# A change to a kernel

A Trainium2 kernel in Tile. Each change is traced through the code before it is run; then its result is given, and at the end why.

## The inputs

From the reference program:

~~~python
kernel_name = 'mk_prb_d4_jaxref_r8_529f4b'
~~~

The reference program's inputs, by name, type and shape:

~~~text
L0_attn_x: float32 [2, 1024, 128]
L0_attn_Wq: float32 [8, 128, 128]
L0_attn_bq: float32 [8, 128]
L0_attn_Wk: float32 [8, 128, 128]
L0_attn_bk: float32 [8, 128]
L0_attn_Wv: float32 [8, 128, 128]
L0_attn_bv: float32 [8, 128]
L0_attn_Wo: float32 [8, 128, 128]
L0_attn_bo: float32 [8, 128]
L0_attn_ln1_s: float32 [8, 128]
L0_attn_ln1_b: float32 [8, 128]
L0_attn_Wf1: float32 [8, 128, 512]
L0_attn_bf1: float32 [8, 512]
L0_attn_Wf2: float32 [8, 512, 128]
L0_attn_bf2: float32 [8, 128]
L0_attn_ln2_s: float32 [8, 128]
L0_attn_ln2_b: float32 [8, 128]
L0_ffn_in_proj_w: float32 [384, 128]
L0_ffn_in_proj_b: float32 [384]
L0_ffn_out_proj_w: float32 [128, 128]
L0_ffn_out_proj_b: float32 [128]
L0_ffn_ln1_g: float32 [128]
L0_ffn_ln1_b: float32 [128]
L0_ffn_ln2_g: float32 [128]
L0_ffn_ln2_b: float32 [128]
L0_ffn_w_group: float32 [128, 4]
L0_ffn_b_group: float32 [4]
L0_ffn_w_expert: float32 [4, 128, 2]
L0_ffn_b_expert: float32 [4, 2]
L0_ffn_w1: float32 [8, 128, 256]
L0_ffn_b1: float32 [8, 256]
L0_ffn_w2: float32 [8, 256, 128]
L0_ffn_b2: float32 [8, 128]
L1_attn_Wq: float32 [128, 128]
L1_attn_Wk: float32 [128, 128]
L1_attn_Wv: float32 [128, 128]
L1_attn_Wf: float32 [128, 256]
L1_attn_g_norm_w: float32 [32]
L1_attn_Wo: float32 [128, 128]
L1_ffn_gate_w: float32 [8, 128]
L1_ffn_W1: float32 [8, 128, 128]
L1_ffn_b1: float32 [8, 128]
L1_ffn_W2: float32 [8, 128, 128]
L1_ffn_b2: float32 [8, 128]
L2_attn_W_in: float32 [128, 512]
L2_attn_conv_w: float32 [256, 1, 4]
L2_attn_conv_b: float32 [256]
L2_attn_W_x: float32 [256, 33]
L2_attn_W_dt: float32 [1, 256]
L2_attn_b_dt: float32 [256]
L2_attn_A_log: float32 [256, 16]
L2_attn_D_param: float32 [256]
L2_attn_W_out: float32 [256, 128]
L2_ffn_gate_w: float32 [14, 128]
L2_ffn_w1: float32 [14, 128, 256]
L2_ffn_b1: float32 [14, 256]
L2_ffn_w2: float32 [14, 256, 128]
L2_ffn_b2: float32 [14, 128]
L3_attn_Wq: float32 [128, 128]
L3_attn_bq: float32 [128]
L3_attn_Wk: float32 [128, 128]
L3_attn_bk: float32 [128]
L3_attn_Wv: float32 [128, 128]
L3_attn_bv: float32 [128]
L3_attn_Wo: float32 [128, 128]
L3_attn_bo: float32 [128]
L3_ffn_w_gate: float32 [352, 128]
L3_ffn_w_up: float32 [352, 128]
L3_ffn_w_down: float32 [128, 352]
~~~

## The kernel

This version passes the check below. Parts that the changes do not touch are left out, as marked.

~~~python
import math
from contextlib import ExitStack
import concourse.bass as bass
import concourse.tile as tile
from concourse import mybir
from concourse._compat import with_exitstack
from concourse.masks import make_identity
F32 = mybir.dt.float32
BF16 = mybir.dt.bfloat16
I32 = mybir.dt.int32
AF = mybir.ActivationFunctionType
ALU = mybir.AluOpType
AX = mybir.AxisListType
PSUM = bass.MemoryType.PSUM
P = 128
B = 2
S = 1024
T = B * S
D = 128
NT = T // P
NTB = S // P
CH = 512
# ... lines 23 to 25 left out
L0_NHEAD = 16
L0_E, L0_EF = 8, 256
L1_H, L1_K, L1_M = 4, 32, 64
# ... lines 29 to 35 left out
def mm(c, out, lhsT, rhs, start=True, stop=True):
    c.nc.tensor.matmul(out, lhsT, rhs, start=start, stop=stop)
def mm_wide(c, out, lhsT, rhs, start=True, stop=True):
    n = rhs.shape[-1]
    for o in range(0, n, CH):
        e = min(n, o + CH)
        mm(c, out[:, o:e], lhsT, rhs[:, o:e], start, stop)
def tt(c, out, a, b, op):
    c.nc.vector.tensor_tensor(out, a, b, op)
def bcast_last(ap, n):
    shape = list(ap.shape)
    return ap.unsqueeze(len(shape)).to_broadcast(shape + [n])
# ... lines 48 to 75 stand in the diff
        ("ln2_s", "L0_attn_ln2_s", 8), ("ln2_b", "L0_attn_ln2_b", 8), ("bf1", "L0_attn_bf1", 32),
        ("m_ln1_g", "L0_ffn_ln1_g", 1), ("m_ln1_b", "L0_ffn_ln1_b", 1), ("m_ln2_g", "L0_ffn_ln2_g", 1),
        ("m_ln2_b", "L0_ffn_ln2_b", 1), ("m_ob", "L0_ffn_out_proj_b", 1),
        ("l3_bq", "L3_attn_bq", 1), ("l3_bk", "L3_attn_bk", 1),
# ... lines 80 to 115 stand in the diff
    mm_wide(c, xc, c.cen_w, r)
    sq = sb.tile([P, n], F32, tag=tags[0], name=f"{tag}_sq")
    nc.scalar.activation(sq, xc, AF.Square)
    var = ps.tile([P, n], F32, tag="mm", name=f"{tag}_var")
    mm_wide(c, var, c.mean_w, sq)
    fac = sb.tile([P, n], F32, tag=tags[1], name=f"{tag}_fac")
    nc.scalar.activation(fac, var, AF.Ln, bias=c.eps[eps])
    nc.scalar.activation(fac, fac, AF.Exp, scale=-0.5)
    if g is None:
        tt(c, out, fac, xc, ALU.mult)
        return
    nc.vector.scalar_tensor_tensor(out, xc, g, fac, ALU.mult, ALU.mult)
    nc.vector.tensor_scalar(out, out, b, None, ALU.add)
def layernorm_all(c, x, out, eps, name):
    tc = c.tc
# ... lines 131 to 150 stand in the diff
        pt = ps.tile([E, CH], F32, tag=tag, name=f"{name}_t{q}")
        for j in range(4):
            c.nc.tensor.transpose(pt[:, j * P : (j + 1) * P], rows[:, 4 * q + j, :], c.ident)
        c.nc.vector.tensor_copy(out[:, q * CH : (q + 1) * CH], pt)
def softmax_last(c, sb, x, name):
    nc = c.nc
    _, A, E = x.shape
    m = sb.tile([P, A], F32, tag=f"{name}_m", name=f"{name}_m")
    nc.vector.tensor_reduce(m, x, AX.X, ALU.max)
    tt(c, x, x, bcast_last(m, E), ALU.subtract)
    nc.scalar.activation(x, x, AF.Exp)
# ... lines 162 to 164 left out
    tt(c, x, x, bcast_last(s, E), ALU.mult)
def first_max(c, sb, x, name):
    nc = c.nc
    _, A, E = x.shape
# ... lines 169 to 171 left out
    tt(c, oh, x, bcast_last(m, E), ALU.is_equal)
# ... lines 173 to 175 left out
    tt(c, oh, oh, bcast_last(first, E), ALU.is_equal)
    return m, oh
def router_logits(c, ps, xT, wr, n, name):
    lg = ps.tile([P, NT, n], F32, tag="lg", name=f"{name}_lg")
    for t in range(NT):
        mm(c, lg[:, t, :], xT[:, t * P : (t + 1) * P], wr)
    return lg
def top_two(c, sb, p, name):
    _, A, E = p.shape
    m1, oh1 = first_max(c, sb, p, f"{name}_1")
    rest = sb.tile([P, A, E], F32, tag=f"{name}_rest", name=f"{name}_rest")
    c.nc.vector.scalar_tensor_tensor(rest, oh1, -4.0, p, ALU.mult, ALU.add)
    m2, oh2 = first_max(c, sb, rest, f"{name}_2")
    return m1, oh1, m2, oh2
def experts(c, sb, ps, acc, xT, w1, w2, b1, combT, F, func, name, after_tiles):
    nc = c.nc
    E, nf = w1.shape[0], F // P
    for e in range(E):
# ... lines 194 to 197 left out
        for ch in range(NCH):
            cs = slice(ch * CH, (ch + 1) * CH)
            wb = ps.tile([P, CH], F32, tag="wb", name=f"{name}_wb_{e}_{ch}")
            mm(c, wb, c.sel[:E, e, :], combT[:, cs])
            for f in range(nf):
                hp = ps.tile([P, CH], F32, tag="hp", name=f"{name}_hp_{e}_{ch}_{f}")
                mm(c, hp, w1t[:, f * P : (f + 1) * P], xT[:, cs])
                h = sb.tile([P, CH], F32, tag="h", name=f"{name}_h_{e}_{ch}_{f}", bufs=3)
                nc.scalar.activation(h, hp, func, bias=b1[:, e * nf + f : e * nf + f + 1])
                tt(c, h, h, wb, ALU.mult)
# ... lines 208 to 218 stand in the diff
def l0_mha(c, w, xT, xnT, r):
    nc, tc = c.nc, c.tc
    HG, HD, NP, NR = 4, 8, 3, 75
    NG = L0_NHEAD // HG
    HT = NTB // 2
    LEAD = 24
    scale = 1.0 / math.sqrt(D // L0_NHEAD)
    with ExitStack() as es:
        wp = es.enter_context(tc.tile_pool(name="mha_w", bufs=1))
        wk = es.enter_context(tc.tile_pool(name="mha_wk", bufs=2))
# ... lines 229 to 240 stand in the diff
            nc.gpsimd.memset(t[:, :, :, HD : HD + 1], 1.0)
            va.append(t)
        qst, kst = [], []
# ... lines 244 to 308 stand in the diff
        def defer(step, fn):
            later.setdefault(step, []).append(fn)
# ... lines 311 to 329 stand in the diff
            mx = maxes[0]
            sc = ps.tile([P, S], F32, tag="mm", name=f"sc{m}")
            mm_wide(c, sc, qst[s % 3][0:72, i, t * P : (t + 1) * P], kst[s % 3][0:72, i, :])
            nc.vector.tensor_reduce(mx[:, t % HT, i : i + 1], sc, AX.X, ALU.max)
            if n % 16 == 15:
                defer(m + 3, lambda: put_max(mx, s, n // 16))
        def put_max(mx, s, h):
            m3 = wk.tile([P, HT, NP, HG], BF16, tag="m3", name=f"m3_{s}_{h}")
            rest = wk.tile([P, HT, HG], F32, tag="mrest", name=f"mrest{s}_{h}")
            nc.vector.tensor_scalar(m3[:, :, 0, :], mx, -1.0, None, ALU.mult)
            nc.vector.scalar_tensor_tensor(rest, mx, -1.0, m3[:, :, 0, :], ALU.mult, ALU.subtract)
            nc.vector.tensor_copy(m3[:, :, 1, :], rest)
            tt(c, m3[:, :, 2, :], rest, m3[:, :, 1, :], ALU.subtract)
            pm = ps.tile([NP * HG, CH], BF16, tag="mm", name=f"pm{s}_{h}")
            for t in range(HT):
                nc.tensor.transpose(pm[:, t * P : (t + 1) * P], m3[:, t].rearrange("p l i -> p (l i)"), ident_b)
            mt = wk.tile([NP * HG, CH], BF16, tag="mt", name=f"mt{s}_{h}")
            nc.scalar.copy(mt, pm)
            for l in range(NP):
# ... lines 349 to 361 stand in the diff
            sums = ps.tile([16, CH], F32, tag="mm", name=f"sums{tag}")
            for g in range(NG):
                mm(c, sums, sums_sel[:, g, :], osb[:, g, cs], g == 0, g == NG - 1)
            rec = wk.tile([16, CH], F32, tag="rec", name=f"rec{tag}")
            nc.scalar.copy(rec, sums)
            flat = wk.tile([P, CH // 8], F32, tag="rflat", name=f"rflat{tag}")
            nc.sync.dma_start(flat, rec.rearrange("h (c x) -> h c x", c=8))
            nc.vector.reciprocal(flat, flat)
            rec2 = wk.tile([16, CH], F32, tag="rec2", name=f"rec2{tag}")
            nc.sync.dma_start(rec2.rearrange("h (c x) -> h c x", c=8), flat)
            def scale_up():
                for g in range(0, NG, 2):
                    rb = ps.tile([P, 2, CH], F32, tag="mm", name=f"rb{tag}_{g}")
                    for k in range(2):
                        mm(c, rb[:, k, :], sums_back[:, g + k].rearrange("p i j -> p (i j)"), rec2)
                    tt(c, osb[:, g : g + 2, cs], osb[:, g : g + 2, cs], rb, ALU.mult)
                defer(step + 10, project)
            def project():
                po = ps.tile([P, CH], F32, tag="mm", name=f"po{tag}")
                for g in range(NG):
                    mm(c, po, woT[:, g, :], osb[:, g, cs], g == 0, g == NG - 1)
# ... lines 383 to 392 stand in the diff
                n = m - LEAD
                if n >= 0:
                    s, k = divmod(n, 32)
                    b, g = divmod(s, NG)
                    h, k = divmod(k, 16)
                    tp, i = divmod(k, HG)
                    cs = slice(h * CH, (h + 1) * CH)
                    if i == 0:
                        exs = []
                        if n % 128 == 0:
                            osb = wk.tile([P, NG, S], F32, tag="osb", name=f"osb{b}", bufs=1)
                    st = ps.tile([P, 2 * CH], F32, tag="mm", name=f"st{n}")
                    for k in range(2):
                        t = 2 * tp + k
                        mm(c, st[:, k * CH : (k + 1) * CH], kst[s % 3][:, i, t * P : (t + 1) * P], qst[s % 3][:, i, cs])
                    ex = wk.tile([P, 2 * CH], F32, tag="ex", name=f"ex{n}", bufs=8)
                    nc.scalar.activation(ex, st, AF.Exp)
                    exs.append(ex)
# ... lines 411 to 423 stand in the diff
def l0_route(c, w, xT, combT):
    nc, tc = c.nc, c.tc
    G, EP = 4, 2
    with tc.tile_pool(name="r0", bufs=1) as sb, tc.tile_pool(name="r0_ps", bufs=1, space=PSUM) as ps:
        wr = sb.tile([P, G + G * EP], F32, tag="wr", name="wr")
        with nc.allow_non_contiguous_dma(reason="a small weight"):
# ... lines 430 to 434 left out
        nc.sync.dma_start(br[:, 0:G], w["L0_ffn_b_group"].partition_broadcast(P))
        nc.sync.dma_start(br[:, G:], w["L0_ffn_b_expert"].rearrange("g e -> (g e)").partition_broadcast(P))
        lg = router_logits(c, ps, xT, wr, G + G * EP, "r0")
        gp = sb.tile([P, NT, G], F32, tag="gp", name="gp")
        tt(c, gp, lg[:, :, 0:G], bcast_mid(br[:, 0:G], NT), ALU.add)
        ep = sb.tile([P, NT, G * EP], F32, tag="ep", name="ep")
        tt(c, ep, lg[:, :, G:], bcast_mid(br[:, G:], NT), ALU.add)
# ... lines 442 to 444 left out
        tmp = sb.tile([P, NT, G * EP], F32, tag="tmp", name="tmp")
        tt(c, tmp.rearrange("p t (g e) -> p (t g) e", e=EP), ep.rearrange("p t (g e) -> p (t g) e", e=EP),
           bcast_last(g_oh.rearrange("p t g -> p (t g)"), EP), ALU.mult)
        esel = sb.tile([P, NT, EP], F32, tag="esel", name="esel")
# ... lines 449 to 451 left out
        tt(c, g_oh, g_oh, bcast_last(g_prob, G), ALU.mult)
        comb = sb.tile([P, NT, G * EP], F32, tag="comb", name="comb")
        cv = comb.rearrange("p t (g e) -> p t g e", e=EP)
        for e in range(EP):
            tt(c, cv[:, :, :, e], g_oh, e_oh[:, :, e : e + 1].to_broadcast([P, NT, G]), ALU.mult)
        transpose_cols(c, ps, combT, comb, "r0")
def l0_moe(c, w, x1, r):
    nc, tc = c.nc, c.tc
    with tc.tile_pool(name="m0", bufs=1) as sb:
# ... lines 461 to 464 left out
        with tc.tile_pool(name="m0_acc", bufs=1, space=PSUM) as pa, tc.tile_pool(name="m0_ps", bufs=2, space=PSUM) as ps:
# ... lines 466 to 468 left out
            def end(ch):
                cs = slice(ch * CH, (ch + 1) * CH)
                mm(c, acc[ch], c.ident, x1[:, cs], False, True)
                nc.vector.tensor_copy(r[:, cs], acc[ch])
            experts(c, sb, ps, acc, x1, w["L0_ffn_w1"], w["L0_ffn_w2"], c.cols["l0_b1"], combT, L0_EF, AF.Relu, "m0", end)
def l0_attn(c, w, xnT, xT):
    nc, tc = c.nc, c.tc
    with tc.tile_pool(name="a0_w", bufs=2) as wp, tc.tile_pool(name="a0", bufs=2) as sb, tc.tile_pool(
        name="a0_y", bufs=2
    ) as yp, tc.tile_pool(name="a0_ps", bufs=4, space=PSUM) as ps:
        y = [xnT[:, b * S : (b + 1) * S] for b in range(B)]
        NF = L0_F // P
        for l in range(L0_LAYERS):
            wqkvo = wp.tile([P, 4, D], F32, tag="wqkvo", name=f"wqkvo{l}")
            for n, key in enumerate(("Wq", "Wk", "Wv", "Wo")):
                nc.sync.dma_start(wqkvo[:, n, :], w[f"L0_attn_{key}"][l])
# ... lines 485 to 488 left out
            def col(key, l=l):
                return c.cols[key][:, l : l + 1]
            def elu1(pq, bias, out, ksum, tag):
                e = sb.tile([P, S], F32, tag="e", name=f"a0_e{tag}")
                nc.scalar.activation(e, pq, AF.Exp, bias=bias)
# ... lines 494 to 498 left out
            for b in range(B):
                tag = f"{l}_{b}"
                pk = ps.tile([P, S], F32, tag="mm", name=f"a0_pk{tag}")
# ... lines 502 to 505 left out
                pv = ps.tile([P, S], F32, tag="mm", name=f"a0_pv{tag}")
                mm_wide(c, pv, wqkvo[:, 2, :], y[b])
                kv = sb.tile([P, 1], F32, tag="kv", name=f"a0_kv{tag}")
                nc.vector.scalar_tensor_tensor(K, pv, col("bv"), K, ALU.add, ALU.mult, accum_out=kv)
                pq = ps.tile([P, S], F32, tag="mm", name=f"a0_pq{tag}")
# ... lines 511 to 521 left out
                pb = ps.tile([P, 1], F32, tag="mm", name=f"a0_pb{tag}")
# ... lines 523 to 530 left out
                pa = ps.tile([P, S], F32, tag="mm", name=f"a0_pa{l}_{b}")
# ... lines 532 to 542 left out
                    ph = ps.tile([P, S], F32, tag="mm", name=f"a0_ph{l}_{b}_{f}")
# ... lines 544 to 547 left out
                pf = ps.tile([P, S], F32, tag="mm", name=f"a0_pf{l}_{b}")
# ... lines 549 to 556 left out
        for b in range(B):
            xb = xT[:, b * S : (b + 1) * S]
            tt(c, xb, xb, y[b], ALU.add)
def layer0(c, w, xT, xnT):
    tc = c.tc
    with tc.tile_pool(name="l0", bufs=1) as sb:
# ... lines 563 to 565 left out
        cols = c.cols
        with tc.tile_pool(name="n0a_sb", bufs=2) as s2, tc.tile_pool(name="n0a_ps", bufs=3, space=PSUM) as ps:
            for b in range(B):
                bs = slice(b * S, (b + 1) * S)
                layernorm(c, s2, ps, r[:, bs], x1[:, bs], S, 1e-5, cols["m_ln1_g"], cols["m_ln1_b"], tag=f"n0a{b}")
        l0_moe(c, w, x1, r)
        with tc.tile_pool(name="n0b_sb", bufs=2) as s2, tc.tile_pool(name="n0b_ps", bufs=3, space=PSUM) as ps:
            for b in range(B):
                bs = slice(b * S, (b + 1) * S)
# ... lines 575 to 577 left out
def l1_gsa_scan(c, w, xnT, oT):
    nc, tc = c.nc, c.tc
    HP = L1_H // 2
    with ExitStack() as es:
        wp = es.enter_context(tc.tile_pool(name="g_w", bufs=1))
        sb = es.enter_context(tc.tile_pool(name="g_sb", bufs=1))
        wk = es.enter_context(tc.tile_pool(name="g_wk", bufs=2))
        ps = es.enter_context(tc.tile_pool(name="g_ps", bufs=2, space=PSUM))
        pa = es.enter_context(tc.tile_pool(name="g_pa", bufs=1, space=PSUM))
        wqkv = wp.tile([P, 3, D], F32, tag="wqkv", name="l1_wqkv")
        for n, key in enumerate(("Wq", "Wk", "Wv")):
# ... lines 589 to 592 left out
        for hp in range(HP):
            rows = slice(64 * hp, 64 * hp + 64)
# ... lines 595 to 606 left out
        for b in range(B):
            xb = xnT[:, b * S : (b + 1) * S]
# ... lines 609 to 611 left out
            for n, dst in enumerate((qT, kT, vT)):
                pq = ps.tile([P, S], F32, tag="bc", name=f"l1_pq{b}_{n}")
# ... lines 614 to 629 left out
            for hp in range(HP):
                rows = slice(64 * hp, 64 * hp + 64)
# ... lines 632 to 659 left out
                for v in range(L1_K):
                    tag = f"{b}_{hp}_{v}"
                    vb = fanned(vT, v, f"l1_vb{tag}")
# ... lines 663 to 671 left out
            sq = sb.tile([P, S], F32, tag="pT", name=f"l1_sq{b}")
# ... lines 673 to 679 left out
            ex = sb.tile([P, NTB, L1_H, L1_K], F32, tag="pr_t", name=f"l1_ex{b}")
# ... lines 681 to 687 left out
def l1_gsa(c, w, xnT, oT):
    nc, tc = c.nc, c.tc
    HM = L1_H * L1_M
    HF = P // 2
    with ExitStack() as es:
        wp = es.enter_context(tc.tile_pool(name="g_w", bufs=1))
        sb = es.enter_context(tc.tile_pool(name="g_sb", bufs=1))
        wk = es.enter_context(tc.tile_pool(name="g_wk", bufs=2))
# ... lines 696 to 729 left out
        with tc.tile_pool(name="g_ps0", bufs=4, space=PSUM) as ps:
# ... lines 731 to 735 left out
                    pq = ps.tile([P, S], F32, tag="mm", name=f"l1_pq{b}_{n}")
# ... lines 737 to 742 left out
                    pk = ps.tile([P, 4, 2, D], F32, tag="mm", name=f"l1_pk{b}_{g}")
# ... lines 744 to 753 left out
                    pz = ps.tile([P, S], F32, tag="mm", name=f"l1_pz{b}_{a}")
# ... lines 755 to 776 left out
            pc = ps.tile([1, 1], F32, tag="mm", name="l1_pc")
# ... lines 778 to 780 left out
        with tc.tile_pool(name="g_ps", bufs=1, space=PSUM) as ps:
# ... lines 782 to 792 left out
                    at = wk.tile([P, L1_H, P], F32, tag="at", name=f"l1_at{tag}")
# ... lines 794 to 819 left out
                    pp = ps.tile([P, 2, P], F32, tag="pp", name=f"l1_pp{tag}")
                    for a in range(2):
                        nc.tensor.transpose(pp[:, a, :], pf[:, a * P : (a + 1) * P], c.ident)
                    pt = wk.tile([P, 2, P], F32, tag="pt", name=f"l1_pt{tag}")
# ... lines 824 to 867 left out
        with tc.tile_pool(name="g_ps1", bufs=2, space=PSUM) as ps:
# ... lines 869 to 872 left out
                ms = ps.tile([P, S], F32, tag="mm", name=f"l1_ms{b}")
# ... lines 874 to 880 left out
def transposed_weight(c, sb, ps, src, name, n=1):
    nc = c.nc
    rows = src.shape[0]
    nat = sb.tile([rows, P], F32, tag=f"{name}_n", name=f"{name}_n")
    nc.sync.dma_start(nat, src)
    pt = ps.tile([P, rows], F32, tag="tw", name=f"{name}_p")
# ... lines 887 to 893 left out
    with tc.tile_pool(name="r1", bufs=1) as sb, tc.tile_pool(name="r1_ps", bufs=1, space=PSUM) as ps:
# ... lines 895 to 913 left out
def layer1(c, w, xT, xnT):
    nc, tc = c.nc, c.tc
    layernorm_all(c, xT, xnT, 1e-5, "n1")
    with tc.tile_pool(name="l1", bufs=1) as sb:
# ... lines 918 to 925 left out
        with tc.tile_pool(name="m1_acc", bufs=1, space=PSUM) as pa, tc.tile_pool(name="m1_ps", bufs=2, space=PSUM) as ps:
# ... lines 927 to 934 left out
def l2_mamba(c, w, xnT, xT):
    nc, tc = c.nc, c.tc
    NH = L2_DI // P
    with ExitStack() as es:
        wp = es.enter_context(tc.tile_pool(name="s_w", bufs=1))
        sb = es.enter_context(tc.tile_pool(name="s_sb", bufs=1))
        wk = es.enter_context(tc.tile_pool(name="s_wk", bufs=2))
        ps = es.enter_context(tc.tile_pool(name="s_ps", bufs=3, space=PSUM))
# ... lines 943 to 960 left out
        for b in range(B):
            xb = xnT[:, b * S : (b + 1) * S]
            xc = sb.tile([P, NH, S], F32, tag="xc", name=f"xc{b}")
            zs = sb.tile([P, NH, S], F32, tag="zs", name=f"zs{b}")
            for a in range(NH):
                px = ps.tile([P, S], F32, tag="mm", name=f"px{b}_{a}")
                mm_wide(c, px, w_in[:, a * P : (a + 1) * P], xb)
                nc.scalar.copy(pre[:, a, PAD:], px)
                pz = ps.tile([P, S], F32, tag="mm", name=f"pz{b}_{a}")
# ... lines 970 to 979 left out
                pr = ps.tile([n, S], F32, tag="mm", name=f"p{key}{b}")
# ... lines 981 to 991 left out
                pd = ps.tile([P, S], F32, tag="mm", name=f"pd{b}_{a}")
# ... lines 993 to 1005 left out
                py = pa.tile([P, S], F32, tag="py", name=f"py{b}_{a}")
# ... lines 1007 to 1010 left out
                    pb = ps.tile([P, S], F32, tag="mm", name=f"pb{tag}")
# ... lines 1012 to 1016 left out
                    pc = ps.tile([P, S], F32, tag="mm", name=f"pc{tag}")
# ... lines 1018 to 1025 left out
            po = ps.tile([P, S], F32, tag="mm", name=f"s_po{b}")
            for k in range(2):
                cs = slice(k * CH, (k + 1) * CH)
# ... lines 1029 to 1032 left out
def l2_route(c, w, xT, combT):
    nc, tc = c.nc, c.tc
    E = L2_E
    with tc.tile_pool(name="r2", bufs=1) as sb, tc.tile_pool(name="r2_ps", bufs=1, space=PSUM) as ps:
# ... lines 1037 to 1052 left out
def layer2(c, w, xT, xnT):
# ... lines 1054 to 1056 left out
    with tc.tile_pool(name="l2", bufs=1) as sb:
# ... lines 1058 to 1061 left out
        with tc.tile_pool(name="m2_acc", bufs=1, space=PSUM) as pa, tc.tile_pool(name="m2_ps", bufs=2, space=PSUM) as ps:
# ... lines 1063 to 1065 left out
            def end(ch):
                cs = slice(ch * CH, (ch + 1) * CH)
# ... lines 1068 to 1072 left out
def l3_attn(c, w, xnT, oT):
    nc, tc = c.nc, c.tc
    scale = D ** -0.5
    with ExitStack() as es:
        wp = es.enter_context(tc.tile_pool(name="t_w", bufs=1))
        sb = es.enter_context(tc.tile_pool(name="t_sb", bufs=1))
        wk = es.enter_context(tc.tile_pool(name="t_wk", bufs=2))
        wT = {}
        with tc.tile_pool(name="t_ps0", bufs=2, space=PSUM) as ps0:
# ... lines 1082 to 1090 left out
        ps = es.enter_context(tc.tile_pool(name="t_ps", bufs=2, space=PSUM))
        pt = es.enter_context(tc.tile_pool(name="t_pt", bufs=1, space=PSUM))
        po = es.enter_context(tc.tile_pool(name="t_po", bufs=2, space=PSUM))
        for b in range(B):
            xb = xnT[:, b * S : (b + 1) * S]
            qT = sb.tile([P, S], F32, tag="qT", name=f"t_q{b}")
            kT = sb.tile([P, S], F32, tag="kT", name=f"t_k{b}")
            for key, dst, bias in (("Wq", qT, "l3_bq"), ("Wk", kT, "l3_bk")):
                pq = ps.tile([P, S], F32, tag="mm", name=f"t_p{key}{b}")
# ... lines 1100 to 1102 left out
            pv = ps.tile([P, NTB, D], F32, tag="mm", name=f"t_pv{b}")
# ... lines 1104 to 1107 left out
            for t in range(NTB):
                n = (t + 1) * P
                sc = ps.tile([P, S], F32, tag="mm", name=f"t_sc{b}_{t}")
# ... lines 1111 to 1124 left out
                tp = pt.tile([P, NTB, P], F32, tag="tp", name=f"t_tp{b}_{t}")
# ... lines 1126 to 1159 left out
def layer3(c, w, xT, xnT, out):
    nc, tc = c.nc, c.tc
    layernorm_all(c, xT, xnT, 1e-5, "n3")
    I = L3_I
    NI = (I + P - 1) // P
    TG = 4
    with tc.tile_pool(name="l3", bufs=1) as sb:
# ... lines 1167 to 1173 left out
        with tc.tile_pool(name="f_ps0", bufs=2, space=PSUM) as ps:
            woT = transposed_weight(c, sb, ps, w["L3_attn_Wo"], "l3_wo")
            with tc.tile_pool(name="f_q0", bufs=1) as qp:
                wn = qp.tile([P, 2 * NI * D + I], F32, tag="wn", name="f_wn")
# ... lines 1178 to 1183 left out
                nc.sync.dma_start(wn[:, 2 * NI * D :], w["L3_ffn_w_down"])
                wq = qp.tile([P, 2 * NI * D + I], F32, tag="wq", name="f_wq")
                fp4(c, qp, wn.rearrange("p (n k) -> p n k", k=16), wq.rearrange("p (n k) -> p n k", k=16), "f_w")
                for n in range(2):
                    tp = ps.tile([P, NI * D], F32, tag="tp", name=f"f_tp{n}")
                    for i in range(NI):
                        o = (n * NI + i) * D
                        nc.tensor.transpose(tp[:, i * D : (i + 1) * D], wq[:, o : o + D], c.ident)
                    nc.vector.tensor_copy(guT[:, n, :], tp[:, :I])
                tp = ps.tile([P, NI * D], F32, tag="tp", name="f_tpd")
                for i in range(NI):
                    k = min(P, I - i * P)
                    o = 2 * NI * D + i * P
                    nc.tensor.transpose(tp[:k, i * D : (i + 1) * D], wq[:, o : o + k], c.ident)
                    nc.vector.tensor_copy(dnT[:k, i, :], tp[:k, i * D : (i + 1) * D])
            with tc.tile_pool(name="f_q1", bufs=1) as qp:
                xt = qp.tile([P, NT, D], F32, tag="xt", name="f_xt")
                for q in range(NT // 4):
                    tp = ps.tile([P, CH], F32, tag="tp", name=f"f_tx{q}")
                    for j in range(4):
                        t = 4 * q + j
                        nc.tensor.transpose(tp[:, j * P : (j + 1) * P], xnT[:, t * P : (t + 1) * P], c.ident)
                    nc.scalar.copy(xt[:, 4 * q : 4 * q + 4, :].rearrange("p t d -> p (t d)"), tp)
                xv = xt.rearrange("p t (n k) -> p (t n) k", k=16)
                fp4(c, qp, xv, xv, "f_x")
                for q in range(NT // 4):
                    tp = ps.tile([P, CH], F32, tag="tp", name=f"f_tq{q}")
                    for j in range(4):
                        nc.tensor.transpose(tp[:, j * P : (j + 1) * P], xt[:, 4 * q + j, :], c.ident)
                    nc.scalar.copy(xqT[:, q * CH : (q + 1) * CH], tp)
        ov = out.rearrange("b (t p) d -> p (b t) d", p=P)
        with tc.tile_pool(name="f", bufs=2) as fp, tc.tile_pool(name="f_ps", bufs=2, space=PSUM) as ps:
            for q in range(NT // TG):
# ... lines 1217 to 1228 left out
                for j in range(TG):
                    t = q * TG + j
                    ts = slice(t * P, (t + 1) * P)
                    tp = ps.tile([P, NI * P], F32, tag="th", name=f"f_th{t}")
                    hT = fp.tile([P, NI, P], F32, tag="hT", name=f"f_hT{t}")
                    for i in range(NI):
                        k = min(P, I - i * P)
                        nc.tensor.transpose(tp[:k, i * P : (i + 1) * P], h[:, j, i * P : i * P + k], c.ident)
                    nc.scalar.copy(hT[:, : NI - 1, :].rearrange("p i t -> p (i t)"), tp[:, : (NI - 1) * P])
                    k = I - (NI - 1) * P
                    nc.scalar.copy(hT[:k, NI - 1, :], tp[:k, (NI - 1) * P :])
                    pf = ps.tile([P, D], F32, tag="pf", name=f"f_pf{t}")
                    mm(c, pf, xT[:, ts], c.ident, True, False)
                    mm(c, pf, oT[:, ts], woT, False, False)
                    mm(c, pf, c.ones[0:1, :], bo, False, False)
# ... lines 1244 to 1246 left out
                    nc.vector.tensor_copy(ot[:, j, :], pf)
                nc.sync.dma_start(ov[:, q * TG : (q + 1) * TG, :], ot)
@with_exitstack
def four_layers(ctx: ExitStack, tc: tile.TileContext, w: dict, out: bass.AP):
    c = Ctx()
    c.nc, c.tc = tc.nc, tc
    xp = ctx.enter_context(tc.tile_pool(name="x", bufs=1))
# ... lines 1254 to 1261 stand in the diff
    layer3(c, w, xT, xnT, out)
_OUTS = [((2, 1024, 128), "float32")]
def kernel(**inputs):
    import numpy as _np
    import concourse.bacc as _bacc
    import concourse.tile as _tile
    from concourse import mybir as _mybir
# ... lines 1269 to 1271 left out
    for name, value in inputs.items():
        a = _np.ascontiguousarray(value)
        arrays[f"in_{name}_dram"] = a
        args[name] = nc.dram_tensor(f"in_{name}_dram", a.shape, _mybir.dt.from_np(a.dtype), kind="ExternalInput").ap()
    outs = []
    for i, (shape, dtype) in enumerate(_OUTS):
        dt = _mybir.dt.from_np(_np.dtype(dtype))
        outs.append(nc.dram_tensor(f"out_{i}_dram", shape, dt, kind="ExternalOutput").ap())
# ... lines 1280 to 1283 left out
~~~

## The check

Each version is built for the chip and then run in the instruction-level simulator with its race detector on. The run must end, and the outputs must be finite and agree with the reference within bounds. A version can fail by a data race, a semaphore race, a deadlock, NaN or inf, wrong values, a read of memory that it has not written, or a refusal by the build. The simulator fills memory that was never written with NaN and refuses most reads of bytes that still belong to an earlier tile. Tile gives a tile its slot at its first write; tiles of one tag take their slots in the order in which the code first writes them, while other ready work may be reordered; a deadlock over slots is found when the kernel is built.

## Change 1, to the kernel above

~~~diff
--- before.py
+++ after.py
@@ -48,28 +48,32 @@
 def bcast_mid(ap, n):
     p, k = ap.shape
     return ap.unsqueeze(1).to_broadcast([p, n, k])
-def setup(c, w):
-    nc, tc, cp, ident = c.nc, c.tc, c.const, c.ident
+def setup(c):
+    nc, cp = c.nc, c.const
+    c.ident = cp.tile([P, P], F32, tag="ident", name="ident")
+    make_identity(nc, c.ident)
+    c.cen_w = cp.tile([P, P], F32, tag="cen_w", name="cen_w")
+    nc.vector.tensor_scalar(c.cen_w, c.ident, -1.0 / D, None, ALU.add)
     c.mean_w = cp.tile([P, P], F32, tag="mean_w", name="mean_w")
     nc.vector.memset(c.mean_w, 1.0 / D)
-    c.cen_w = cp.tile([P, P], F32, tag="cen_w", name="cen_w")
-    nc.vector.tensor_scalar(c.cen_w, ident, -1.0 / D, None, ALU.add)
-    c.tiny = cp.tile([P, 1], F32, tag="tiny", name="tiny")
-    nc.vector.memset(c.tiny, 1e-30)
-    c.ones = cp.tile([P, P], F32, tag="ones", name="ones")
-    nc.vector.memset(c.ones, 1.0)
-    c.ones_row = cp.tile([1, CH], F32, tag="ones_row", name="ones_row")
-    nc.vector.memset(c.ones_row, 1.0)
     c.eps = {}
     for n, v in enumerate((1e-5, 1e-6)):
         t = cp.tile([P, 1], F32, tag=f"eps{n}", name=f"eps{n}")
         nc.vector.memset(t, v)
         c.eps[v] = t
+def setup_rest(c):
+    nc, cp = c.nc, c.const
+    c.tiny = cp.tile([P, 1], F32, tag="tiny", name="tiny")
+    nc.gpsimd.memset(c.tiny, 1e-30)
+    c.ones = cp.tile([P, P], F32, tag="ones", name="ones")
+    nc.gpsimd.memset(c.ones, 1.0)
     c.sel = cp.tile([16, 16, P], F32, tag="sel", name="sel")
-    nc.vector.tensor_copy(c.sel, bcast_last(ident[0:16, 0:16], P))
+    nc.gpsimd.tensor_copy(c.sel, bcast_last(c.ident[0:16, 0:16], P))
     c.iota = cp.tile([P, 16], F32, tag="iota", name="iota")
     for e in range(16):
         nc.gpsimd.memset(c.iota[:, e : e + 1], float(e))
+def load_rows(c, w, sb):
+    nc, cp = c.nc, c.const
     rows1 = [
         ("bq", "L0_attn_bq", 8), ("bk", "L0_attn_bk", 8), ("bv", "L0_attn_bv", 8), ("bo", "L0_attn_bo", 8),
         ("ln1_s", "L0_attn_ln1_s", 8), ("ln1_b", "L0_attn_ln1_b", 8), ("bf2", "L0_attn_bf2", 8),
@@ -80,36 +84,36 @@
         ("conv_b", "L2_attn_conv_b", 2), ("b_dt", "L2_attn_b_dt", 2), ("D", "L2_attn_D_param", 2),
         ("l1_b1", "L1_ffn_b1", 8), ("gnorm", None, 1),
     ]
-    rows2 = [("l0_b1", "L0_ffn_b1", 16), ("l2_b1", "L2_ffn_b1", 28), ("m_ib", "L0_ffn_in_proj_b", 3)]
+    rows2 = [("l0_b1", "L0_ffn_b1", 16), ("l2_b1", "L2_ffn_b1", 28)]
     c.cols = {}
-    with tc.tile_pool(name="rows", bufs=1) as rp, tc.tile_pool(name="rows_ps", bufs=1, space=PSUM) as pp:
-        for n, rows in enumerate((rows1, rows2)):
-            total = sum(r[2] for r in rows)
-            rt = rp.tile([total, P], F32, tag=f"rows{n}", name=f"rows{n}")
-            at = 0
-            for i, (key, src, k) in enumerate(rows):
-                eng = nc.sync if i % 2 else nc.scalar
-                if src is None:
-                    for h in range(L1_H):
-                        eng.dma_start(rt[at : at + 1, h * 32 : (h + 1) * 32], w["L1_attn_g_norm_w"].unsqueeze(0))
-                elif len(w[src].shape) == 1:
-                    eng.dma_start(rt[at : at + k, :], w[src].rearrange("(a p) -> a p", p=P))
-                elif w[src].shape[1] == P:
-                    eng.dma_start(rt[at : at + k, :], w[src])
-                else:
-                    m = w[src].shape[1] // P
-                    v = w[src].rearrange("l (a p) -> l a p", p=P)
-                    for l in range(w[src].shape[0]):
-                        eng.dma_start(rt[at + l * m : at + (l + 1) * m, :], v[l])
-                at += k
-            ps = pp.tile([P, total], F32, tag=f"rows_ps{n}", name=f"rows_ps{n}")
-            nc.tensor.transpose(ps, rt, ident[:total, :total])
+    loaded = []
+    for n, rows in enumerate((rows1, rows2)):
+        total = sum(r[2] for r in rows)
+        rt = sb.tile([total, P], F32, tag=f"rows{n}", name=f"rows{n}")
+        loaded.append((rt, rows, total))
+        at = 0
+        for key, src, k in rows:
+            if src is None:
+                for h in range(L1_H):
+                    nc.sync.dma_start(rt[at : at + 1, h * 32 : (h + 1) * 32], w["L1_attn_g_norm_w"].unsqueeze(0))
+            elif len(w[src].shape) == 1:
+                nc.sync.dma_start(rt[at : at + k, :], w[src].rearrange("(a p) -> a p", p=P))
+            elif w[src].shape[1] == P:
+                nc.sync.dma_start(rt[at : at + k, :], w[src])
+            else:
+                nc.sync.dma_start(rt[at : at + k, :], w[src].rearrange("l (a p) -> (l a) p", p=P))
+            at += k
+    def turn(ps):
+        for n, (rt, rows, total) in enumerate(loaded):
+            pt = ps.tile([P, total], F32, tag="mm", name=f"rows_ps{n}")
+            nc.tensor.transpose(pt, rt, c.ident[:total, :total])
             ct = cp.tile([P, total], F32, tag=f"cols{n}", name=f"cols{n}")
-            nc.vector.tensor_copy(ct, ps)
+            nc.vector.tensor_copy(ct, pt)
             at = 0
             for key, _, k in rows:
                 c.cols[key] = ct[:, at : at + k]
                 at += k
+    return turn
 def layernorm(c, sb, ps, r, out, n, eps, g=None, b=None, tag="ln", tags=("ln_sq", "ln_fac")):
     nc = c.nc
     xc = ps.tile([P, n], F32, tag="mm", name=f"{tag}_xc")
@@ -131,20 +135,6 @@
     with tc.tile_pool(name=f"{name}_sb", bufs=2) as sb, tc.tile_pool(name=f"{name}_ps", bufs=3, space=PSUM) as ps:
         for b in range(B):
             layernorm(c, sb, ps, x[:, b * S : (b + 1) * S], out[:, b * S : (b + 1) * S], S, eps, tag=f"{name}{b}")
-def load_x(c, x_dram, xT):
-    nc, tc = c.nc, c.tc
-    with tc.tile_pool(name="ld", bufs=1) as sb, tc.tile_pool(name="ld_ps", bufs=2, space=PSUM) as ps:
-        xt = sb.tile([P, NT, D], F32, tag="xt", name="xt")
-        src = x_dram.rearrange("b (t p) d -> p (b t) d", p=P)
-        for q in range(4):
-            (nc.scalar if q % 2 else nc.sync).dma_start(xt[:, 4 * q : 4 * q + 4, :], src[:, 4 * q : 4 * q + 4, :])
-        ident = c.ident = c.const.tile([P, P], F32, tag="ident", name="ident")
-        make_identity(nc, ident)
-        for q in range(4):
-            pt = ps.tile([P, CH], F32, tag="pt", name=f"pt{q}")
-            for j in range(4):
-                nc.tensor.transpose(pt[:, j * P : (j + 1) * P], xt[:, 4 * q + j, :], c.ident)
-            nc.vector.tensor_copy(xT[:, q * CH : (q + 1) * CH], pt)
 def transpose_cols(c, ps, out, rows, name, tag="tr"):
     E = rows.shape[2]
     for q in range(NT // 4):
@@ -208,11 +198,11 @@
                 mm(c, acc[ch], w2t[:, f, :], h, start=False, stop=False)
     for ch in range(NCH):
         after_tiles(ch)
-def split3(c, wk, x, out, name, bufs=2):
+def split3(c, wk, x, out, name, bufs=2, rtag="split_r", p=P):
     nc = c.nc
     n = x.shape[-1]
     nc.scalar.copy(out[:, 0, :], x)
-    rest = wk.tile([P, n], F32, tag="split_r", name=f"{name}_r", bufs=bufs)
+    rest = wk.tile([p, n], F32, tag=rtag, name=f"{name}_r", bufs=bufs)
     tt(c, rest, x, out[:, 0, :], ALU.subtract)
     nc.scalar.copy(out[:, 1, :], rest)
     tt(c, out[:, 2, :], rest, out[:, 1, :], ALU.subtract)
@@ -229,12 +219,16 @@
         dp = es.enter_context(tc.tile_pool(name="mha_d", bufs=1, space=bass.MemoryType.DRAM))
         ps = es.enter_context(tc.tile_pool(name="mha_ps", bufs=3, space=PSUM))
         pav = es.enter_context(tc.tile_pool(name="mha_av", bufs=1, space=PSUM))
-        wn = wk.tile([P, 3, D], F32, tag="ex", name="wn", bufs=8)
-        nc.sync.dma_start(wn, w["L0_ffn_in_proj_w"].rearrange("(a p) d -> p a d", p=P))
-        won = wk.tile([P, D], F32, tag="ex", name="won", bufs=8)
-        nc.sync.dma_start(won, w["L0_ffn_out_proj_w"])
-        vb = wp.tile([P, D], F32, tag="vb", name="vb")
-        nc.sync.dma_start(vb, w["L0_ffn_in_proj_b"][2 * D : 3 * D].partition_broadcast(P))
+        xt = wp.tile([P, NT, D], F32, tag="xt", name="xt")
+        src = w["L0_attn_x"].rearrange("b (t p) d -> p (b t) d", p=P)
+        for q in range(4):
+            (nc.scalar if q % 2 else nc.sync).dma_start(xt[:, 4 * q : 4 * q + 4, :], src[:, 4 * q : 4 * q + 4, :])
+        setup(c)
+        def turn_x(q):
+            pt = ps.tile([P, CH], F32, tag="mm", name=f"pt{q}")
+            for j in range(4):
+                nc.tensor.transpose(pt[:, j * P : (j + 1) * P], xt[:, 4 * q + j, :], c.ident)
+            nc.vector.tensor_copy(xT[:, q * CH : (q + 1) * CH], pt)
         va = []
         for b in range(B):
             t = wp.tile([P, NTB, L0_NHEAD, HD + 1], F32, tag=f"va{b}", name=f"va{b}")
@@ -244,65 +238,91 @@
         for n in range(3):
             qst.append(wp.tile([NR, HG, S], BF16, tag=f"qst{n}", name=f"qst{n}"))
             kst.append(wp.tile([NR, HG, S], BF16, tag=f"kst{n}", name=f"kst{n}"))
-            nc.gpsimd.memset(kst[n], 1.0)
+        one = wp.tile([NR - 72, S], BF16, tag="one", name="one")
+        nc.vector.memset(one, 1.0)
+        for n in range(3):
+            nc.gpsimd.dma_start(kst[n][72:NR], one.unsqueeze(1).to_broadcast([NR - 72, HG, S]))
+        wn = wk.tile([P, 3, D], F32, tag="ex", name="wn", bufs=8)
+        nc.scalar.dma_start(wn, w["L0_ffn_in_proj_w"].rearrange("(a p) d -> p a d", p=P))
+        bqk = wp.tile([P, 2], F32, tag="bqk", name="bqk")
+        with nc.allow_non_contiguous_dma(reason="a small vector"):
+            nc.sync.dma_start(bqk, w["L0_ffn_in_proj_b"][0 : 2 * D].rearrange("(a p) -> p a", p=P))
+        won = wk.tile([P, D], F32, tag="ex", name="won", bufs=8)
+        nc.scalar.dma_start(won, w["L0_ffn_out_proj_w"])
+        vb = wp.tile([P, D], F32, tag="vb", name="vb")
+        nc.sync.dma_start(vb, w["L0_ffn_in_proj_b"][2 * D : 3 * D].partition_broadcast(P))
+        wT = wp.tile([P, 3, D], F32, tag="wT", name="wT")
+        qbias = wp.tile([P, 1], F32, tag="qbias", name="qbias")
+        ident_b = wp.tile([P, P], BF16, tag="ident_b", name="ident_b")
+        nc.vector.tensor_copy(ident_b, c.ident)
         avs = []
         for h in range(2):
             t = pav.tile([P, CH], F32, tag=f"av{h}", name=f"av{h}")
             nc.vector.memset(t, 0.0)
             avs.append(t)
-        wT = wp.tile([P, 3, D], F32, tag="wT", name="wT")
-        pt = ps.tile([P, 3, D], F32, tag="mm", name="pt_w")
-        for a in range(3):
-            nc.tensor.transpose(pt[:, a, :], wn[:, a, :], c.ident)
-        nc.scalar.copy(wT, pt)
-        qbias = wp.tile([P, 1], F32, tag="qbias", name="qbias")
-        nc.vector.tensor_scalar(qbias, c.cols["m_ib"][:, 0:1], scale, None, ALU.mult)
-        ident_b = wp.tile([P, P], BF16, tag="ident_b", name="ident_b")
-        nc.vector.tensor_copy(ident_b, c.ident)
+        def turn_weights():
+            pt = ps.tile([P, 3, D], F32, tag="mm", name="pt_w")
+            for a in range(3):
+                nc.tensor.transpose(pt[:, a, :], wn[:, a, :], c.ident)
+            nc.scalar.copy(wT, pt)
+            nc.vector.tensor_scalar(qbias, bqk[:, 0:1], scale, None, ALU.mult)
         scr = []
         for b in range(B):
-            bs = slice(b * S, (b + 1) * S)
-            xb = xnT[:, bs]
-            layernorm(c, wk, ps, xT[:, bs], xb, S, 1e-5, tag=f"n0{b}", tags=("x32", "split_r"))
-            parts = []
-            for a, bias, f in ((1, c.cols["m_ib"][:, 1:2], 1.0), (0, qbias, scale)):
-                pq = ps.tile([P, S], F32, tag="mm", name=f"pq{b}_{a}")
-                mm_wide(c, pq, wT[:, a, :], xb)
-                x32 = wk.tile([P, S], F32, tag="x32", name=f"x32{b}_{a}")
-                nc.scalar.activation(x32, pq, AF.Identity, bias=bias, scale=f)
-                x3 = wk.tile([P, NP, S], BF16, tag="x3", name=f"x3{b}_{a}")
-                split3(c, wk, x32, x3, f"sp{b}_{a}")
-                d = dp.tile([NP, P, S], BF16, tag=f"scr{b}_{a}", name=f"scr{b}_{a}")
-                for e in range(NP):
-                    (nc.sync if a else nc.gpsimd).dma_start(d[e], x3[:, e, :])
-                parts.append(d)
-            scr.append((parts[1], parts[0]))
-            pv = ps.tile([P, NTB, D], F32, tag="mm", name=f"pv{b}")
-            for t in range(NTB):
-                mm(c, pv[:, t, :], xb[:, t * P : (t + 1) * P], wT[:, 2, :])
-            for t in range(NTB):
-                tt(c, va[b][:, t, :, 0:HD], pv[:, t, :].rearrange("p (h j) -> p h j", j=HD),
+            scr.append([dp.tile([NP, HD, L0_NHEAD, S], BF16, tag=f"scr{b}_{a}", name=f"scr{b}_{a}") for a in range(2)])
+        def norm(b, o):
+            cs = slice(b * S + o, b * S + o + CH)
+            xc = ps.tile([P, CH], F32, tag="mm", name=f"n0_xc{b}_{o}")
+            mm(c, xc, c.cen_w, xT[:, cs])
+            sq = wk.tile([P, CH], F32, tag="x32", name=f"n0_sq{b}_{o}")
+            nc.scalar.activation(sq, xc, AF.Square)
+            var = ps.tile([P, CH], F32, tag="mm", name=f"n0_var{b}_{o}")
+            mm(c, var, c.mean_w, sq)
+            fac = wk.tile([P, CH], F32, tag="fac", name=f"n0_fac{b}_{o}")
+            nc.scalar.activation(fac, var, AF.Ln, bias=c.eps[1e-5])
+            nc.scalar.activation(fac, fac, AF.Exp, scale=-0.5)
+            tt(c, xnT[:, cs], fac, xc, ALU.mult)
+        def split(b, o, a):
+            cs = slice(b * S + o, b * S + o + CH)
+            bias, f = ((qbias, scale), (bqk[:, 1:2], 1.0))[a]
+            pq = ps.tile([P, CH], F32, tag="mm", name=f"pq{b}_{o}_{a}")
+            mm(c, pq, wT[:, a, :], xnT[:, cs])
+            x32 = wk.tile([P, CH], F32, tag="x32", name=f"x32{b}_{o}_{a}")
+            nc.scalar.activation(x32, pq, AF.Identity, bias=bias, scale=f)
+            x3 = wk.tile([P, NP, CH], BF16, tag="x3", name=f"x3{b}_{o}_{a}", bufs=4)
+            split3(c, wk, x32, x3, f"sp{b}_{o}_{a}")
+            for e in range(NP):
+                (nc.gpsimd, nc.sync)[a].dma_start(
+                    scr[b][a][e, :, :, o : o + CH].rearrange("j h s -> h j s"), x3[:, e, :]
+                )
+        def values(b, g):
+            pv = ps.tile([P, 4, D], F32, tag="mm", name=f"pv{b}_{g}")
+            for n in range(4):
+                t = 4 * g + n
+                mm(c, pv[:, n, :], xnT[:, b * S + t * P : b * S + (t + 1) * P], wT[:, 2, :])
+            for n in range(4):
+                tt(c, va[b][:, 4 * g + n, :, 0:HD], pv[:, n, :].rearrange("p (h j) -> p h j", j=HD),
                    vb.rearrange("p (h j) -> p h j", j=HD), ALU.add)
         woT = wp.tile([P, NG, D], F32, tag="woT", name="woT")
-        wop = wk.tile([P, NG, HG, 32], F32, tag="ex", name="wop", bufs=8)
-        nc.vector.memset(wop, 0.0)
-        for g in range(NG):
-            nc.vector.tensor_copy(
-                wop[:, g, :, 0:HD], won[:, g * 32 : (g + 1) * 32].rearrange("p (i j) -> p i j", j=HD)
-            )
-        pt2 = ps.tile([P, NG, D], F32, tag="mm", name="pt_wo")
-        for g in range(NG):
-            nc.tensor.transpose(pt2[:, g, :], wop[:, g].rearrange("p i j -> p (i j)"), c.ident)
-        nc.scalar.copy(woT, pt2)
         sums_sel = wp.tile([P, NG, 16], F32, tag="sums_sel", name="sums_sel")
-        nc.vector.memset(sums_sel, 0.0)
         sums_back = wp.tile([16, NG, HG, 32], F32, tag="sums_back", name="sums_back")
-        for g in range(NG):
-            nc.vector.tensor_copy(
-                sums_sel[:, g, g * HG : (g + 1) * HG],
-                c.ident.rearrange("p (i j) -> p i j", j=32)[:, :, HD],
-            )
-            nc.vector.tensor_copy(sums_back[:, g], bcast_last(c.ident[0:16, g * HG : (g + 1) * HG], 32))
+        def ends():
+            wop = wk.tile([P, NG, HG, 32], F32, tag="ex", name="wop", bufs=8)
+            nc.vector.memset(wop, 0.0)
+            for g in range(NG):
+                nc.vector.tensor_copy(
+                    wop[:, g, :, 0:HD], won[:, g * 32 : (g + 1) * 32].rearrange("p (i j) -> p i j", j=HD)
+                )
+            pt2 = ps.tile([P, NG, D], F32, tag="mm", name="pt_wo")
+            for g in range(NG):
+                nc.tensor.transpose(pt2[:, g, :], wop[:, g].rearrange("p i j -> p (i j)"), c.ident)
+            nc.scalar.copy(woT, pt2)
+            nc.vector.memset(sums_sel, 0.0)
+            for g in range(NG):
+                nc.vector.tensor_copy(
+                    sums_sel[:, g, g * HG : (g + 1) * HG],
+                    c.ident.rearrange("p (i j) -> p i j", j=32)[:, :, HD],
+                )
+                nc.vector.tensor_copy(sums_back[:, g], bcast_last(c.ident[0:16, g * HG : (g + 1) * HG], 32))
         NS = B * NG
         maxes = [None]
         later = {}
@@ -311,19 +331,19 @@
         def load_stacks(s):
             b, g = divmod(s, NG)
             q, k = qst[s % 3], kst[s % 3]
-            qd, kd = scr[b]
-            rows = slice(32 * g, 32 * g + 32)
-            kv = kd[:, rows, :].rearrange("l (i j) s -> l j i s", j=HD)
-            qv = qd[:, rows, :].rearrange("l (i j) s -> l j i s", j=HD)
+            hs = slice(HG * g, HG * g + HG)
             for a in range(NP):
-                for e in range(NP):
-                    at = 24 * a + HD * e
-                    nc.sync.dma_start(k[at : at + HD], kv[e])
-                    nc.gpsimd.dma_start(q[at : at + HD], qv[a])
+                at = slice(NP * HD * a, NP * HD * (a + 1))
+                nc.sync.dma_start(k[at].rearrange("p i s -> p (i s)"),
+                                  scr[b][1][:, :, hs, :].rearrange("e j i s -> (e j) (i s)"))
+                nc.gpsimd.dma_start(
+                    q[at].rearrange("p i s -> p (i s)"),
+                    scr[b][0][a, :, hs, :].rearrange("j i s -> j (i s)").unsqueeze(0).to_broadcast([NP, HD, HG * S]),
+                )
         def find_max(m):
             s, n = divmod(m, 32)
             t, i = divmod(n, HG)
-            if n == 0:
+            if n == 0 and s:
                 load_stacks(s)
             if n % 16 == 0:
                 maxes[0] = wk.tile([P, HT, HG], F32, tag="maxes", name=f"maxes{s}_{n}", bufs=3)
@@ -349,13 +369,12 @@
                 (nc.sync, nc.gpsimd, nc.sync)[l].dma_start(
                     qst[s % 3][72 + l : 73 + l, :, h * CH : (h + 1) * CH], mt[l * HG : (l + 1) * HG, :]
                 )
-        def weigh(s, h, tp, exs):
+        def weigh(s, h, t, exs):
             b, g = divmod(s, NG)
-            for k in range(2):
-                t = 2 * tp + k
-                for i in range(HG):
-                    mm(c, avs[h][32 * i : 32 * i + HD + 1, :], va[b][:, t, g * HG + i, :],
-                       exs[i][:, k * CH : (k + 1) * CH], t == 0, t == NTB - 1)
+            o = t % 2 * CH
+            for i in range(HG):
+                mm(c, avs[h][32 * i : 32 * i + HD + 1, :], va[b][:, t, g * HG + i, :],
+                   exs[i][:, o : o + CH], t == 0, t == NTB - 1)
         def finish(b, h, osb, step):
             tag = f"{b}_{h}"
             cs = slice(h * CH, (h + 1) * CH)
@@ -383,10 +402,31 @@
                 at = slice(b * S + h * CH, b * S + (h + 1) * CH)
                 nc.vector.scalar_tensor_tensor(r[:, at], po, c.cols["m_ob"], xnT[:, at], ALU.add, ALU.add)
             defer(step + 6, scale_up)
-        late = None
         osb = None
         n_max = 32 * NS
         with tc.manual_schedule(engines={mybir.EngineType.PE}):
+            turn_x(0)
+            turn_x(1)
+            turn_weights()
+            norm(0, 0)
+            norm(0, CH)
+            for o in (0, CH):
+                for a in (1, 0):
+                    split(0, o, a)
+            load_stacks(0)
+            values(0, 0)
+            values(0, 1)
+            turn_x(2)
+            turn_x(3)
+            for n, o in enumerate((0, CH)):
+                defer(4 + 4 * n, lambda o=o: norm(1, o))
+                defer(12 + 4 * n, lambda o=o: split(1, o, 1))
+                defer(20 + 4 * n, lambda o=o: split(1, o, 0))
+                defer(28 + 4 * n, lambda n=n: values(1, n))
+            defer(40, ends)
+            turn_rows = load_rows(c, w, wp)
+            defer(44, lambda: turn_rows(ps))
+            setup_rest(c)
             for m in range(LEAD + n_max):
                 for fn in later.pop(m, ()):
                     fn()
@@ -411,13 +451,14 @@
                 if m < n_max:
                     find_max(m)
                 if n >= 0 and i == HG - 1:
-                    def weighed(s=s, h=h, tp=tp, exs=exs, osb=osb, b=b, g=g, cs=cs, m=m):
-                        weigh(s, h, tp, exs)
-                        if tp == HT - 1:
+                    def weighed(t, s=s, h=h, exs=exs, osb=osb, b=b, g=g, cs=cs, m=m):
+                        weigh(s, h, t, exs)
+                        if t == NTB - 1:
                             nc.scalar.copy(osb[:, g, cs], avs[h])
                             if g == NG - 1:
-                                defer(m + 8, lambda: finish(b, h, osb, m + 8))
-                    defer(m + 3, weighed)
+                                defer(m + 10, lambda: finish(b, h, osb, m + 10))
+                    for k in range(2):
+                        defer(m + 3 + 2 * k, lambda t=2 * tp + k, f=weighed: f(t))
             while later:
                 for fn in later.pop(min(later)):
                     fn()
@@ -1254,8 +1295,6 @@
     c.const = ctx.enter_context(tc.tile_pool(name="const", bufs=1))
     xT = xp.tile([P, T], F32, tag="xT", name="xT")
     xnT = xp.tile([P, T], F32, tag="xnT", name="xnT")
-    load_x(c, w["L0_attn_x"], xT)
-    setup(c, w)
     layer0(c, w, xT, xnT)
     layer1(c, w, xT, xnT)
     layer2(c, w, xT, xnT)
~~~

### Trace

1. Hunks in diff order.
 - `setup` splits into `setup` (ident, cen_w, mean_w, eps) and `setup_rest` (tiny, ones, sel, iota, on GpSimd). `ones_row` goes.
 - `load_rows` replaces the rows block: tiles `rows0/1` come from the passed pool, all loads go on `nc.sync`, and `turn` transposes through PSUM tag `mm`. `m_ib` leaves `rows2`.
 - `load_x` is removed; `split3` gains `rtag` and `p`.
 - `l0_mha` head: adds `xt`, `setup(c)`, `turn_x`, the `one` rows sent by DMA into `kst[n][72:NR]`, and `bqk`. `wn` and `won` stay in tag `ex`, bufs 8.
 - Helpers `turn_weights`, `norm`, `split`, `values`, `ends`; `scr` becomes [3, 8, 16, S] DRAM tiles.
 - `load_stacks` has fewer, merged DMAs; `find_max` loads only for `s` nonzero.
 - `weigh` handles one `t`; `weighed` runs at m+3 and m+5.
 - A prologue and deferred work stand inside `manual_schedule`.
 - `four_layers` drops `load_x` and `setup`.

2. `kst` rows. The full memset of 1.0 is gone. Scores read `kst[..][0:72]` and later all 75 rows. Rows 72:75 come from `one`, [3, 1024] broadcast to [3, 4, 1024], equal to `kst[n][72:NR]`. Rows 0:72 come from `load_stacks`, at a=0: 0:24, a=1: 24:48, a=2: 48:72. Every row has a writer, and no load overwrites 72:75.

3. Does the new `scr` layout keep the features aligned? `x3[:, e, :]` has partition h*8+j, and the destination `"j h s -> h j s"` is [16, 8, 512], which walks h then j. In `load_stacks`, row 24a+8e+j of k is part e, column j, heads 4g..4g+3. The old code wrote `kv[e]` at `24 * a + HD * e`: the same. For q, part a is repeated over e by `to_broadcast([NP, HD, HG * S])`: the same as `qv[a]`. `scr[b][0]` is q (qbias, scale), and `scr[b][1]` is k. The partition side steps only in dim 0. The layout agrees.

4. Is each deferred producer ahead of its reader? Batch 1: norm at steps 4 and 8, k splits at 12 and 16, q splits at 20 and 24, values at 28 and 32. Stack s=4 is loaded at m=128. Stack 0 is loaded in the prologue after all four `split(0, ...)` calls. `c.cols["m_ob"]` is set by `turn_rows` at 44 and read in `project`, after n=127. `woT` and `sums_sel`, from step 40, are also read there. All producers precede their readers.

5. PSUM: `mm` has three slots of 4 KiB, six banks, plus av0 and av1, eight in all. `values` uses 2 KiB and `rows_ps` less. No new bank is needed.

6. `weigh` order. The last head of a pair is at m=27, 31, 35, 39 (n=3, 7, 11, 15). Even t runs at 30, 34, 38, 42; odd t at 32, 36, 40, 44. So t rises 0 to 7, with start at 0 and stop at 7. The `avs[h]` copy follows t=7 at 44, and the next use of the other half is in order. Sums are unaffected.

7. How many `ex` slots are live? Eight exist. Each `ex` is last read by the odd `weigh`, now at m+5 instead of the earlier m+3. In the steady state, by the end of step m+4 the group's four and the next four are live: exactly eight. Step m+5 runs its deferred work first, so the odd `weigh` frees four before the next `ex`. Alone, the count fits.

8. But `won` is also in tag `ex`. It is first written in the prologue (`nc.scalar.dma_start(won, ...)`), and its only readers are the copies in `ends`: `wop[:, g, :, 0:HD], won[:, ...]`. `ends` is at `defer(40, ends)`. Hence seven slots remain for `ex` through step 39. `wn` is last read by `turn_weights`, so its slot is free.

9. First trip: ex0 to ex6 (steps 24 to 30) fill seven. ex7 at step 31 lacks a slot until the t=1 `weigh` at step 32. PE order there is st7, sc31, `values(1, 1)`, then that `weigh`, none of which needs ex7. `mm` has st7 held and two slots cycling through VectorE. Nothing closes a cycle; ex7 follows.

10. Middle trip: ex8 to ex10 are live with ex4 to ex7 and `won`. ex11 at step 35 waits for t=3 at step 36, where no other deferred function stands ahead. This closes as well.

11. Step 39: ex8 to ex11 are not free, because their t=5 read is at step 40. ex12, ex13, ex14 and `won` bring the count to 4+3+1=8. ex15 needs a slot that only t=5 or the release of `won` can give.

12. Which comes first in step 40's list? `defer(40, ends)` is called before the loop; `weighed` for t=5 is appended at m=35. `for fn in later.pop(m, ())` runs `ends` first. The PE stream then has the four `nc.tensor.transpose(pt2[:, g, :], wop[:, g]...)` before the t=5 matmuls. The block is under `manual_schedule(engines={mybir.EngineType.PE})`, whose plain meaning is that PE keeps code order.

13. `wop = wk.tile(..., tag="ex", bufs=8)` is first written by the memset in `ends`, after ex15 in tag order, and would itself need a slot with all eight taken. The cycle: the transposes wait for `wop`; `wop` waits for ex15 and a slot; both wait for a release. `won` is released only by copies into `wop`, and ex8 to ex11 only by t=5 on PE behind the transposes. Could ex12 to ex14 free earlier? Their reads are at 42 and 44, later still. No other tile holds the tag.

14. Remaining places: `bqk` is written by DMA before `turn_weights` reads it; `ident` is made in `setup` before `turn_x`; `setup_rest` on GpSimd touches SBUF only, which the Trainium skill allows. Left-out uses of `ones_row` cannot be judged.

15. Weighing: data layout, writers and banks hold. The slot cycle at step 40 does not depend on timing, since tag order and PE code order are fixed. The forecast is a deadlock over `ex` slots found when the kernel is built. The doubt is whether PE order is really held to code order across those transposes.

Verdict before the run: it deadlocks (chance of passing: 12 in 100).

### Result

The version deadlocked.

~~~text
DeadlockException: Deadlock detected!
Tile ex15_704 (needed by I-705, InstActivation from kernel.py::449) is waiting for a slot of tag 'ex' of pool 'mha_wk' (bufs=8); all of that tag's slots are held by ex10_651, ex11_660, ex12_673, ex13_682, ex14_695, ex8_606, ex9_622, won_119.
If the tiles on a line above must be live at the same time, raise bufs= for their tag or give some of them another tag.
  line 1319, in kernel: with _tile.TileContext(nc) as tc:
~~~

## Trying a fix

Steps 8 to 13 found it. `ex15_704` needs a slot of tag `ex` of `mha_wk` (bufs=8); `ex8_606` to `ex14_695` and `won_119` hold all eight. `defer(40, ends)` set it off. `ends` must finish with `won` and `wop` before ex0 at step 24, which costs no memory.

~~~diff
--- before.py
+++ after.py
@@ -424,5 +424,5 @@
                 defer(20 + 4 * n, lambda o=o: split(1, o, 0))
                 defer(28 + 4 * n, lambda n=n: values(1, n))
-            defer(40, ends)
+            defer(22, ends)
             turn_rows = load_rows(c, w, wp)
             defer(44, lambda: turn_rows(ps))
~~~

At step 22 no ex tile precedes `wop`, so it finds a free slot, and its transposes depend on no later PE work. All eight slots then serve ex; each odd `weigh` frees four before the next group needs them. `pt2` passes through one `mm` slot as before, and no bytes are added. The remaining risk is a fault hidden behind the deadlock, such as an SBUF total, a race, or wrong values from the merged DMAs. Chance of passing: 80 in 100.

The patched version passed the check.

The run confirms that with `ends` at step 22 the slot cycle is gone; the patched version was not run on a chip. The patch cures the fault for the check and gives up part of the deferral, 22 instead of 40. "`ends` must finish" before ex0 is too strong: taking `won` and `wop` out of the tag would likely do. "no ex tile precedes `wop`" holds for the numbered tiles ex0 onward only: `wn` and `won` have the tag too and are written earlier, but with eight slots `wop` still finds a free one.

## Why change 1 failed

The deciding rule is settled Tile behaviour: a tile takes its slot at its first write, in code order within a tag. `manual_schedule` adds that PE keeps the order of the code, so work deferred into the loop can stand ahead of the matmuls that would free its slot. Before the change, `wn`, `won` and `wop` used the tag too, but their last uses were written before the loop.

On a chip. The build stops while the instructions are being ordered, so no program exists and nothing reaches a chip.

The trace in hindsight. The forecast was right. Steps 11 to 13 decided it.

Step 4 is false in one place: "`woT` and `sums_sel`, from step 40, are also read there", meaning `project`. `sums_sel` is read in `finish`, first at step 145 (last head of the half at m=135, then m+10), where n is 121. That is still after step 40.

The deadlock bears out the reading in step 15 that PE order is held across those transposes. Step 14 left uses of `ones_row` on left-out lines open; the patched version does not restore it and passed.

To carry over. When one-time setup is deferred into a pipelined loop with a fixed PE order, count its long-lived tiles against the `bufs` of the tag they share with the loop. Then check whether the deferred step itself first writes a tile of that tag ahead of the work that frees slots.
